# A change to a kernel

A Trainium2 kernel in Tile for eight cores. Each change is traced through the code before it is run; then its result is given, and at the end why.

## The inputs

From the reference program:

~~~python
kernel_name = 'mk_xattn_ffn_d1_seqx_r8_0a059a'
~~~

The reference program's inputs, by name, type and shape, before any split over the cores:

~~~text
x: bfloat16 [4, 256, 256]
ctx_1024: bfloat16 [4, 256, 128]
L0_xattn_in_proj_w: bfloat16 [256, 128]
L0_xattn_conv_w: bfloat16 [256, 4]
L0_xattn_conv_b: bfloat16 [256]
L0_xattn_x_proj_w: bfloat16 [40, 256]
L0_xattn_dt_proj_w: bfloat16 [256, 8]
L0_xattn_dt_proj_b: bfloat16 [256]
L0_xattn_A_log: bfloat16 [256, 16]
L0_xattn_D: bfloat16 [256]
L0_ffn_Wg: bfloat16 [256, 8]
L0_ffn_w1: bfloat16 [8, 256, 1024]
L0_ffn_w2: bfloat16 [8, 1024, 256]
~~~

## The kernel

This version passes the check below.

~~~python
from concourse import mybir
import concourse.bass as bass
ALU = mybir.AluOpType
ACT = mybir.ActivationFunctionType
ENG = mybir.EngineType
BF = mybir.dt.bfloat16
F32 = mybir.dt.float32
RG = [list(range(8))]
AX = mybir.AxisListType.X
def input_shard_spec():
    batch = ("core_a", "core_b")
    return {
        "x": (batch, None, None),
        "ctx_1024": (batch, None, None),
        "L0_xattn_dt_proj_w": ("hbm", None),
        "L0_xattn_dt_proj_b": ("hbm",),
        "L0_xattn_A_log": ("hbm", None),
        "L0_xattn_D": ("hbm",),
        "L0_ffn_w1": (("core_a", "core_b", "hbm"), None, None),
        "L0_ffn_w2": (("core_a", "core_b", "hbm"), None, None),
    }
NCH = 2
CAP = 320.0
EPS = 1e-5
CHUNKS = [(0, 64, 8), (64, 64, 8), (128, 128, 4)]
GROUPS = [(0, 0), (0, 8), (1, 0), (1, 8), (2, 0), (2, 4), (2, 8), (2, 12)]
def kernel(tc, ins, outs):
    nc = tc.nc
    with tc.sbuf_pool(name="sb", bufs=1) as sb, tc.sbuf_pool(name="wk", bufs=2) as wk, tc.psum_pool(name="ps", bufs=1) as ps:
        ev01 = sb.tile([128, 2, 8, 64], BF, name="ev01")
        ev2 = sb.tile([128, 8, 128], BF, name="ev2")
        widths = [128, 64, 64]
        red = [sb.tile([128, 8, n], BF, name=f"red{i}") for i, n in enumerate(widths)]
        fin = [sb.tile([128, 8, n], BF, name=f"fin{i}") for i, n in enumerate(widths)]
        with tc.collective(replica_groups=RG, shared_outs=[t[:] for t in [ev01, ev2] + red + fin], sems=9) as cc:
            with tc.manual_schedule(engines={ENG.PE, ENG.DVE, ENG.Activation, ENG.Pool, ENG.SP}):
                body(tc, nc, ins, outs[0], sb, wk, ps, cc, ev01, ev2, red, fin)
def body(tc, nc, ins, out, sb, wk, ps, cc, ev01, ev2, red, fin):
    x, ctx = ins["x"], ins["ctx_1024"]
    V, S, T, P = nc.vector, nc.scalar, nc.tensor, nc.gpsimd
    ident = sb.tile([128, 128], BF, name="ident")
    ones = sb.tile([128, 256], BF, name="ones")
    V.memset(ones[:], 1.0)
    P.affine_select(out=ident[:], in_=ones[:, 0:128], compare_op=ALU.is_equal, fill=0.0, base=0, pattern=[[-1, 128]], channel_multiplier=1)
    ctx_sb = sb.tile([128, 2, 128], BF, name="ctx_sb")
    nc.sync.dma_start(out=ctx_sb[:], in_=ctx[0].rearrange("(t p) d -> p t d", p=128))
    ip = sb.tile([128, 2, 128], BF, name="ip")
    nc.scalar.dma_start(out=ip[:], in_=ins["L0_xattn_in_proj_w"].rearrange("(t p) d -> p t d", p=128))
    cw = sb.tile([128, 2, 4], BF, name="cw")
    nc.scalar.dma_start(out=cw[:], in_=ins["L0_xattn_conv_w"].rearrange("(t p) k -> p t k", p=128))
    al = sb.tile([128, 16], BF, name="al")
    nc.sync.dma_start(out=al[:], in_=ins["L0_xattn_A_log"][:, :])
    xf = sb.tile([128, 2, 256], BF, name="xf")
    nc.sync.dma_start(out=xf[:], in_=x[0].rearrange("(t p) d -> p t d", p=128))
    xp = sb.tile([40, 256], BF, name="xp")
    nc.sync.dma_start(out=xp[:], in_=ins["L0_xattn_x_proj_w"][:, :])
    cb = sb.tile([128, 2], BF, name="cb")
    nc.sync.dma_start(out=cb[:], in_=ins["L0_xattn_conv_b"].rearrange("(t p) -> p t", p=128))
    dtw = sb.tile([128, 8], BF, name="dtw")
    nc.sync.dma_start(out=dtw[:], in_=ins["L0_xattn_dt_proj_w"][:, :])
    dtb = sb.tile([128, 1], BF, name="dtb")
    nc.sync.dma_start(out=dtb[:], in_=ins["L0_xattn_dt_proj_b"].rearrange("(p o) -> p o", o=1))
    w1 = sb.tile([128, 2, 1024], BF, name="w1")
    nc.sync.dma_start(out=w1[:], in_=ins["L0_ffn_w1"][0].rearrange("(t p) f -> p t f", p=128))
    dv = sb.tile([128, 1], BF, name="dv")
    nc.sync.dma_start(out=dv[:], in_=ins["L0_xattn_D"].rearrange("(p o) -> p o", o=1))
    wg = sb.tile([128, 2, 8], BF, name="wg")
    nc.sync.dma_start(out=wg[:], in_=ins["L0_ffn_Wg"].rearrange("(t p) k -> p t k", p=128))
    w2 = sb.tile([128, 8, 256], BF, name="w2")
    nc.sync.dma_start(out=w2[:], in_=ins["L0_ffn_w2"][0].rearrange("(t p) d -> p t d", p=128))
    S.preload_act_table_set("natural_log_exp_and_others")
    an = sb.tile([128, 16], BF, name="an")
    S.activation(an[:], al[:], ACT.Exp)
    S.preload_act_table_set("silu_and_others")
    wps = ps.tile([128, 256], F32, name="wps", tag="y", bufs=1)
    def keep_busy(n):
        for _ in range(n):
            T.matmul(wps[:], ones[:, 0:128], ones[:], start=True, stop=True)
    pidt = nc.tensor.partition_id()
    keep_busy(4)
    pid = nc.vector.partition_id()
    cwf = sb.tile([128, 8], F32, name="cwf")
    dg = sb.tile([128, 8, 128], BF, name="dg")
    cen = sb.tile([128, 128], BF, name="cen")
    V.memset(cen[:], 1.0 / 256)
    ncen = sb.tile([128, 128], BF, name="ncen")
    V.memset(ncen[:], -1.0 / 256)
    xin = sb.tile([128, 2, 4 + 256], BF, name="xin")
    V.memset(xin[:, :, 0:4], 0.0)
    wgx = sb.tile([128, 2, 9], BF, name="wgx")
    V.memset(wgx[:], 1.0 / 256)
    epsc = sb.tile([128, 2], F32, name="epsc")
    V.memset(epsc[:, 0:1], EPS)
    V.memset(epsc[:, 1:2], -0.5)
    onesf = sb.tile([128, 4 * NCH], F32, name="onesf")
    V.memset(onesf[:], 1.0)
    zb = sb.tile([128, 248], BF, name="zb")
    P.memset(zb[:], 1.0)
    P.affine_select(out=zb[:], in_=zb[:], compare_op=ALU.is_ge, fill=0.0, base=1920, pattern=[[-16, 248]], channel_multiplier=1)
    P.affine_select(out=zb[:], in_=zb[:], compare_op=ALU.is_ge, fill=0.0, base=15 - 1920, pattern=[[16, 248]], channel_multiplier=-1)
    ust = sb.tile([128, 128], BF, name="ust")
    P.affine_select(out=ust[:], in_=ones[:, 0:128], compare_op=ALU.is_gt, fill=0.0, base=0, pattern=[[1, 128]], channel_multiplier=-1)
    dA, db, hh = [], [], []
    for s, (_, w, _) in enumerate(CHUNKS):
        dA.append(sb.tile([128, 16, w + 2], F32, name=f"dA{s}"))
        db.append(sb.tile([128, 16, w + 2], BF, name=f"db{s}"))
        hh.append(sb.tile([128, 16, w + 2], BF, name=f"hh{s}"))
        P.memset(dA[s][:, :, 0:2], 0.0)
        P.memset(db[s][:, :, 0:2], 0.0)
    sel = sb.tile([128, 128, 16], BF, name="sel")
    selA = sb.tile([128, 128, 16], BF, name="selA")
    idw = ident[:].unsqueeze(2).broadcast_to([128, 128, 16])
    idc = sb.tile([128, 128], BF, name="idc")
    V.tensor_tensor(idc[:], ident[:], cen[:], op=ALU.subtract)
    pt = ps.tile([128, 256], BF, name="pt", tag="pre", bufs=2)
    for t in range(2):
        T.transpose(pt[:, t * 128:(t + 1) * 128], ctx_sb[:, t, :], ident[:])
    cT = sb.tile([128, 256], BF, name="cT")
    V.tensor_copy(cT[:], pt[:])
    pip = ps.tile([128, 256], BF, name="pip", tag="pre", bufs=2)
    for t in range(2):
        T.transpose(pip[:, t * 128:(t + 1) * 128], ip[:, t, :], ident[:])
    V.tensor_copy(cwf[:], cw[:].rearrange("p t k -> p (t k)"))
    ipT = sb.tile([128, 256], BF, name="ipT")
    V.tensor_copy(ipT[:], pip[:])
    keep_busy(1)
    pxi = [ps.tile([128, 256], F32, name=f"pxi{t}", tag="bc", bufs=3) for t in range(2)]
    for t in range(2):
        T.matmul(pxi[t][:], ipT[:, t * 128:(t + 1) * 128], cT[:], start=True, stop=True)
    for i in range(4):
        V.tensor_scalar(dg[:, i, :], ident[:], cwf[:, i:i + 1], None, op0=ALU.mult)
    S.copy(xin[:, 1, 4:], pxi[1][:])
    V.tensor_copy(xin[:, 0, 4:], pxi[0][:])
    for i in range(4, 8):
        V.tensor_scalar(dg[:, i, :], ident[:], cwf[:, i:i + 1], None, op0=ALU.mult)
    px = ps.tile([128, 2, 40], BF, name="px", tag="pre", bufs=2)
    for t in range(2):
        T.transpose(px[:, t, :], xp[:, t * 128:(t + 1) * 128], ident[0:40, 0:40])
    pd = ps.tile([8, 128], BF, name="pd", tag="pre", bufs=2)
    T.transpose(pd[:], dtw[:], ident[:])
    xr = sb.tile([128, 256], BF, name="xr")
    V.tensor_copy(xr[:].unsqueeze(1), xf[:, bass.ds(pid % 2, 1), :])
    st = sb.tile([128, 6], F32, name="st")
    V.bn_stats(st[:], xr[:])
    mv = sb.tile([128, 2], F32, name="mv")
    V.bn_aggr(mv[:], st[:])
    zr = sb.tile([128, 1], F32, name="zr")
    zm = sb.tile([128, 1], F32, name="zm")
    P.tensor_tensor(zr[:], mv[:, 1:2], epsc[:, 0:1], op=ALU.add)
    P.tensor_tensor(zr[:], zr[:], epsc[:, 1:2], op=ALU.pow)
    dtT = sb.tile([8, 128], BF, name="dtT")
    V.tensor_copy(dtT[:], pd[:])
    pu = [ps.tile([128, 256], F32, name=f"pu{t}", tag="out", bufs=2) for t in range(2)]
    u = sb.tile([128, 2, 256], BF, name="u")
    wdt = sb.tile([128, 2, 128], BF, name="wdt")
    sz = sb.tile([128, 256], F32, name="sz")
    xpr = sb.tile([128, 2, 2, 8, 16], BF, name="xpr")
    pdt = ps.tile([128, 2, 128], F32, name="pdt", tag="bc", bufs=3)
    for t in range(2):
        for k in range(4):
            T.matmul(pu[t][:], dg[:, t * 4 + k, :], xin[:, t, k + 1:k + 257], start=(k == 0), stop=(k == 3))
        S.activation(u[:, t, :], pu[t][:], ACT.Silu, bias=cb[:, t:t + 1])
        if t == 0:
            for t_ in range(2):
                T.matmul(pdt[:, t_, :], xp[0:8, t_ * 128:(t_ + 1) * 128], dtT[:], start=True, stop=True)
    V.scalar_tensor_tensor(zm[:], mv[:, 0:1], -1.0, zr[:], op0=ALU.mult, op1=ALU.mult)
    for t in range(2):
        V.tensor_copy(xpr[:, t], px[:, t, 8:40].rearrange("p (j n) -> p j n", j=2).unsqueeze(2).broadcast_to([128, 2, 8, 16]))
    V.tensor_copy(wdt[:], pdt[:])
    S.activation(sz[:], xr[:], ACT.Silu, scale=zr[:], bias=zm[:])
    S.preload_act_table_set("natural_log_exp_and_others")
    V.tensor_tensor(selA[:], idw, an[:].unsqueeze(1).broadcast_to([128, 128, 16]), op=ALU.mult)
    pxt = ps.tile([128, 256], BF, name="pxt", tag="pre", bufs=2)
    for t in range(2):
        T.transpose(pxt[:, t * 128:(t + 1) * 128], xf[:, t, bass.ds((pidt % 2) * 128, 128)], ident[:])
    xT = sb.tile([128, 256], BF, name="xT")
    pdl = ps.tile([128, 256], F32, name="pdl", tag="out", bufs=2)
    for t in range(2):
        T.matmul(pdl[:], wdt[:, t, :], u[:, t, :], start=(t == 0), stop=(t == 1))
    pbc = ps.tile([128, 2, 256], F32, name="pbc", tag="bc", bufs=3)
    for j in range(2):
        for t in range(2):
            T.matmul(pbc[:, j, :], xpr[:, t, j].rearrange("p a n -> p (a n)"), u[:, t, :], start=(t == 0), stop=(t == 1))
    dtbf = sb.tile([128, 1], F32, name="dtbf")
    V.tensor_copy(dtbf[:], dtb[:])
    vb = sb.tile([128, 256], F32, name="vb")
    dl = sb.tile([128, 256], BF, name="dl")
    du = sb.tile([128, 256], BF, name="du")
    uo = sb.tile([128, 256], BF, name="uo")
    bc = sb.tile([128, 2, 256], BF, name="bc")
    def half(c):
        return slice(c * 128, (c + 1) * 128)
    def delta_v(c):
        V.tensor_scalar(vb[:, half(c)], pdl[:, half(c)], dtbf[:], 30.0, op0=ALU.add, op1=ALU.min)
    def delta_s(c):
        S.activation(vb[:, half(c)], vb[:, half(c)], ACT.Exp)
        S.activation(vb[:, half(c)], vb[:, half(c)], ACT.Ln, bias=1.0)
    def delta_u(c):
        V.scalar_tensor_tensor(dl[:, half(c)], pdl[:, half(c)], dtbf[:], vb[:, half(c)], op0=ALU.add, op1=ALU.max)
        V.tensor_tensor(du[:, half(c)], dl[:, half(c)], uo[:, half(c)], op=ALU.mult)
    delta_v(0)
    delta_s(0)
    V.tensor_copy(uo[:].unsqueeze(1), u[:, bass.ds(pid % 2, 1), :])
    V.tensor_copy(bc[:, 0, :], pbc[:, 0, :])
    V.tensor_copy(sel[:], idw)
    keep_busy(2)
    delta_u(0)
    dd = sb.tile([128, 128], BF, name="dd")
    dvf = sb.tile([128, 1], F32, name="dvf")
    x2 = [sb.tile([128, 128], BF, name=f"x2_{c}") for c in range(NCH)]
    pys, hcs, pdus = {}, {}, {}
    def gr(g):
        s, t0 = GROUPS[g]
        l0, w, nt = CHUNKS[s]
        return s, t0, nt, l0, w
    def bc_dA(g):
        s, t0, nt, l0, w = gr(g)
        pdb = ps.tile([128, nt, w], F32, name="pdb", tag="bc", bufs=3)
        for t in range(t0, t0 + nt):
            T.matmul(pdb[:, t - t0, :], selA[:, t * 8:(t + 1) * 8, :].rearrange("p e n -> p (e n)"), dl[:, l0:l0 + w], start=True, stop=True)
        return pdb
    def ex_dA(g, pdb):
        s, t0, nt, l0, w = gr(g)
        S.activation(dA[s][:, t0:t0 + nt, 2:], pdb[:], ACT.Exp, scale=-1.0)
    def bc_du(g):
        s, t0, nt, l0, w = gr(g)
        pdu = ps.tile([128, nt, w], F32, name="pdu", tag="bc", bufs=3)
        for t in range(t0, t0 + nt):
            T.matmul(pdu[:, t - t0, :], sel[:, t * 8:(t + 1) * 8, :].rearrange("p e n -> p (e n)"), du[:, l0:l0 + w], start=True, stop=True)
        pdus[g] = pdu
    def ev_du(g):
        s, t0, nt, l0, w = gr(g)
        d = wk.tile([128, nt, w], BF, name="dub", bufs=3)
        S.copy(d[:], pdus[g][:])
        pdus[g] = d
    def bm(g):
        s, t0, nt, l0, w = gr(g)
        V.tensor_tensor(db[s][:, t0:t0 + nt, 2:], pdus[g][:], bc[:, 0, l0:l0 + w].unsqueeze(1).broadcast_to([128, nt, w]), op=ALU.mult)
    def scan(g):
        s, t0, nt, l0, w = gr(g)
        r = slice(t0, t0 + nt)
        if s:
            wp = CHUNKS[s - 1][1] + 2
            V.tensor_copy(db[s][:, r, 1:2], hh[s - 1][:, r, wp - 1:wp])
        V.tensor_tensor_scan(hh[s][:, r, :].rearrange("p t l -> p (t l)"), dA[s][:, r, :].rearrange("p t l -> p (t l)"), db[s][:, r, :].rearrange("p t l -> p (t l)"), 0.0, ALU.mult, ALU.add)
    def cm(g, eng):
        s, t0, nt, l0, w = gr(g)
        hc = wk.tile([128, nt, w], BF, name="hc", bufs=3)
        eng.tensor_tensor(hc[:], hh[s][:, t0:t0 + nt, 2:], bc[:, 1, l0:l0 + w].unsqueeze(1).broadcast_to([128, nt, w]), op=ALU.mult)
        hcs[g] = hc
    def ysum(g):
        s, t0, nt, l0, w = gr(g)
        if t0 == 0:
            pys[s] = ps.tile([128, w], F32, name="py", tag="y", bufs=1)
            T.matmul(pys[s][:], dd[:], uo[:, l0:l0 + w], start=True, stop=False)
        for t in range(t0, t0 + nt):
            T.matmul(pys[s][:], zb[:, 120 - 8 * t:248 - 8 * t], hcs[g][:, t - t0, :], start=False, stop=(t == 15))
    every = [ev01[:, 0], ev01[:, 1], ev2[:]]
    def finish_x2(s):
        l0, w, _ = CHUNKS[s]
        xs = x2[l0 // 128][:, l0 % 128:l0 % 128 + w]
        ym = wk.tile([128, w], F32, name="ym")
        V.tensor_tensor(ym[:], pys[s][:], sz[:, l0:l0 + w], op=ALU.mult)
        V.tensor_tensor(xs, ym[:], xT[:, l0:l0 + w], op=ALU.add)
        inc = cc.remote_dma_broadcast_einops(every[s], xs, remote_sem=cc.sems[s], repeat="R p f -> S p R f")
        cc.wait_inc(cc.sems[s], inc, acquire=[every[s]])
    w1c = sb.tile([128, 2, 1024], BF, name="w1c")
    def center(t, q):
        pc = ps.tile([128, 512], F32, name="pc", tag="pre", bufs=2)
        T.matmul(pc[:], idc[:], w1[:, t, q * 512:(q + 1) * 512], start=True, stop=False)
        T.matmul(pc[:], ncen[:], w1[:, 1 - t, q * 512:(q + 1) * 512], start=False, stop=True)
        S.copy(w1c[:, t, q * 512:(q + 1) * 512], pc[:])
    hs = [sb.tile([128, 8, 4, 128], BF, name=f"hs{c}") for c in range(NCH)]
    ct = [sb.tile([128, 4, 256], BF, name=f"ct{c}") for c in range(NCH)]
    def rhs(s, t):
        return every[s].rearrange("p (b t) l -> p t b l", t=2)[:, t]
    def relu(dst, src, eng):
        if eng == "A":
            S.activation(dst, src, ACT.Relu)
        else:
            V.tensor_scalar(dst, src, 0.0, None, op0=ALU.max)
    def up01(s, fp, eng="A"):
        ph = ps.tile([128, 2, 4, 64], F32, name="ph", tag="pre", bufs=2)
        for j in range(2):
            f = 2 * fp + j
            for t in range(2):
                T.matmul(ph[:, j], w1c[:, t, f * 128:(f + 1) * 128], rhs(s, t), start=(t == 0), stop=(t == 1))
        relu(hs[0][:, 2 * fp:2 * fp + 2, :, s * 64:(s + 1) * 64], ph[:], eng)
    def up2(f, eng="A"):
        ph = ps.tile([128, 4, 128], F32, name="ph", tag="pre", bufs=2)
        for t in range(2):
            T.matmul(ph[:], w1c[:, t, f * 128:(f + 1) * 128], rhs(2, t), start=(t == 0), stop=(t == 1))
        relu(hs[1][:, f], ph[:], eng)
    def down(c, b, po):
        for f in range(8):
            T.matmul(po[:, b % 2, :], hs[c][:, f, b, :], w2[:, f, :], start=(f == 0), stop=(f == 7))
    maskall = sb.tile([128, 4, NCH], F32, name="maskall")
    gall = sb.tile([128, 4, NCH], F32, name="gall")
    sq01 = sb.tile([128, 8, 128], BF, name="sq01")
    sq2 = sb.tile([128, 8, 128], BF, name="sq2")
    def route(c):
        pr = ps.tile([128, 4, 10], F32, name="pr", tag="y", bufs=1)
        for b in range(4):
            for t in range(2):
                if c:
                    T.matmul(pr[:, b, 0:9], ev2[:, 2 * b + t, :], wgx[:, t, :], start=(t == 0), stop=(t == 1))
                else:
                    for s in range(2):
                        T.matmul(pr[s * 64:(s + 1) * 64, b, 0:9], ev01[:, s, 2 * b + t, :], wgx[:, t, :], start=(t == 0), stop=(t == 1))
            for t in range(2):
                T.matmul(pr[:, b, 9:10], (sq2 if c else sq01)[:, 2 * b + t, :], cen[:, 0:1], start=(t == 0), stop=(t == 1))
        yield
        rt = wk.tile([128, 4, 10], F32, name="rt")
        V.tensor_copy(rt[:], pr[:])
        var = wk.tile([128, 4, 1], F32, name="var")
        V.tensor_tensor(var[:], rt[:, :, 8:9], rt[:, :, 8:9], op=ALU.mult)
        V.tensor_tensor(var[:], rt[:, :, 9:10], var[:], op=ALU.subtract)
        V.tensor_scalar(var[:], var[:], 0.0, EPS, op0=ALU.max, op1=ALU.add)
        yield
        rstd = wk.tile([128, 4, 1], F32, name="rstd")
        S.activation(rstd[:], var[:], ACT.Ln)
        yield
        S.activation(rstd[:], rstd[:], ACT.Exp, scale=-0.5)
        yield
        lg = wk.tile([128, 4, 8], F32, name="lg")
        V.tensor_tensor(lg[:], rt[:, :, 0:8], rstd[:].broadcast_to([128, 4, 8]), op=ALU.mult)
        mx = wk.tile([128, 4, 8], F32, name="mx")
        for b in range(4):
            V.max(mx[:, b, :], lg[:, b, :])
        ex = wk.tile([128, 4, 8], F32, name="ex")
        V.tensor_tensor(ex[:], lg[:], mx[:, :, 0:1].broadcast_to([128, 4, 8]), op=ALU.subtract)
        V.tensor_tensor(maskall[:, :, c:c + 1], lg[:, :, bass.ds(pid, 1)], mx[:, :, 1:2], op=ALU.is_ge)
        yield
        S.activation(ex[:], ex[:], ACT.Exp)
        yield
        sm = wk.tile([128, 4], F32, name="sm")
        V.tensor_reduce(sm[:], ex[:], AX, ALU.add)
        g1 = wk.tile([128, 4, 1], F32, name="g1")
        V.tensor_tensor(g1[:], ex[:, :, bass.ds(pid, 1)], rstd[:], op=ALU.mult)
        V.reciprocal(sm[:], sm[:])
        V.tensor_tensor(g1[:], g1[:], maskall[:, :, c:c + 1], op=ALU.mult)
        V.tensor_tensor(gall[:, :, c:c + 1], g1[:], sm[:].unsqueeze(2), op=ALU.mult)
        yield
    gf = sb.tile([128, 4, NCH], F32, name="gf")
    def capacity():
        mflat = maskall[:].rearrange("p b c -> p (b c)")
        cum = sb.tile([128, 4 * NCH], F32, name="cum")
        V.tensor_tensor_scan(cum[:], onesf[:], mflat, 0.0, ALU.mult, ALU.add)
        mb = sb.tile([128, 4 * NCH], BF, name="mb")
        V.tensor_copy(mb[:], mflat)
        cb2 = sb.tile([128, 4 * NCH], BF, name="cb2")
        V.tensor_tensor(cb2[:], cum[:], mflat, op=ALU.subtract)
        pp = ps.tile([128, 4 * NCH], F32, name="pp", tag="y", bufs=1)
        T.matmul(pp[:], ust[:], mb[:], start=True, stop=False)
        T.matmul(pp[:], ones[:, 0:128], cb2[:], start=False, stop=True)
        V.scalar_tensor_tensor(gf[:].rearrange("p b c -> p (b c)"), pp[:], CAP, gall[:].rearrange("p b c -> p (b c)"), op0=ALU.is_lt, op1=ALU.mult)
    b0 = bc_dA(0)
    ex_dA(0, b0)
    bc_du(0)
    b1 = bc_dA(1)
    ex_dA(1, b1)
    bm(0)
    V.tensor_copy(bc[:, 1, :], pbc[:, 1, :])
    bc_du(1)
    bm(1)
    b2 = bc_dA(2)
    ex_dA(2, b2)
    scan(0)
    bc_du(2)
    V.tensor_copy(dvf[:], dv[:])
    V.tensor_scalar(dd[:], ident[:], dvf[:], None, op0=ALU.mult)
    V.tensor_copy(xT[:], pxt[:])
    center(0, 0)
    cm(0, P)
    scan(1)
    b3 = bc_dA(3)
    ex_dA(3, b3)
    center(1, 0)
    ysum(0)
    cm(1, V)
    bm(2)
    center(0, 1)
    ysum(1)
    finish_x2(0)
    center(1, 1)
    bc_du(3)
    pg = ps.tile([128, 2, 8], F32, name="pg", tag="pre", bufs=2)
    for t in range(2):
        T.matmul(pg[:, t, :], idc[:], wg[:, t, :], start=True, stop=False)
        T.matmul(pg[:, t, :], ncen[:], wg[:, 1 - t, :], start=False, stop=True)
    S.copy(wgx[:, :, 0:8], pg[:])
    delta_v(1)
    delta_s(1)
    scan(2)
    cm(2, P)
    delta_u(1)
    bm(3)
    scan(3)
    up01(0, 0)
    b4 = bc_dA(4)
    ex_dA(4, b4)
    bc_du(4)
    up01(0, 1)
    up01(0, 2)
    ysum(2)
    bc5 = bc_dA(5)
    cm(3, V)
    bm(4)
    up01(0, 3)
    ex_dA(5, bc5)
    ysum(3)
    finish_x2(1)
    P.tensor_tensor(sq01[:, :, 0:64], ev01[:, 0], ev01[:, 0], op=ALU.mult)
    scan(4)
    cm(4, P)
    bc_du(5)
    ev_du(5)
    bm(5)
    scan(5)
    P.tensor_tensor(sq01[:, :, 64:128], ev01[:, 1], ev01[:, 1], op=ALU.mult)
    b6 = bc_dA(6)
    ex_dA(6, b6)
    bc_du(6)
    ev_du(6)
    bm(6)
    cm(5, P)
    up01(1, 0)
    up01(1, 1)
    r0 = route(0)
    next(r0)
    b7 = bc_dA(7)
    ex_dA(7, b7)
    bc_du(7)
    scan(6)
    cm(6, P)
    next(r0)
    next(r0)
    ysum(4)
    up01(1, 2)
    next(r0)
    bm(7)
    scan(7)
    up01(1, 3)
    ysum(5)
    po = ps.tile([128, 2, 256], F32, name="po", tag="out", bufs=2)
    down(0, 0, po)
    ysum(6)
    cm(7, V)
    down(0, 1, po)
    S.copy(ct[0][:, 0:2, :], po[:])
    next(r0)
    next(r0)
    ysum(7)
    finish_x2(2)
    po = ps.tile([128, 2, 256], F32, name="po", tag="out", bufs=2)
    down(0, 2, po)
    down(0, 3, po)
    S.copy(ct[0][:, 2:4, :], po[:])
    next(r0)
    V.tensor_tensor(sq2[:], ev2[:], ev2[:], op=ALU.mult)
    up2(0)
    up2(1)
    r1 = route(1)
    next(r1)
    next(r1)
    up2(2)
    next(r1)
    up2(3)
    next(r1)
    up2(4)
    next(r1)
    up2(5)
    next(r1)
    up2(6)
    next(r1)
    up2(7)
    cs = [sb.tile([128, 8, 128], BF, name=f"cs{c}") for c in range(NCH)]
    NQ = 3
    pieces = [(0, [0, 1, 2, 3]), (1, [0, 1]), (1, [2, 3])]
    def block(i):
        c, bs = pieces[i]
        return cs[c][:, 2 * bs[0]:2 * bs[-1] + 2, :].rearrange("p a d -> p (a d)").rearrange("p (s f) -> p s f", s=8)
    def send(i):
        inc = cc.remote_dma_broadcast_einops(red[i][:], block(i), remote_sem=cc.sems[3 + i], rearrange="R p S f -> S p R f")
        cc.wait_inc(cc.sems[3 + i], inc, acquire=[red[i][:]])
    def gate(c, b, src, eng):
        dst = cs[c][:, 2 * b:2 * b + 2, :].rearrange("p a d -> p (a d)")
        if eng == "A":
            S.activation(dst, src, ACT.Copy, scale=gf[:, b, c:c + 1])
        else:
            V.tensor_scalar(dst, src, gf[:, b, c:c + 1], None, op0=ALU.mult)
    def total(i):
        c, bs = pieces[i]
        n = 32 * len(bs)
        pf = ps.tile([128, n], F32, name="pf", tag="y", bufs=1)
        if len(bs) == 4:
            T.matmul(pf[:], x2[c][:], ident[:], start=True, stop=False)
        else:
            T.matmul(pf[:], ev2[:, bass.ds(pidt // 2 + 2 * bs[0], 1), :].rearrange("p o l -> p (o l)"), ident[:, bass.ds((pidt % 2) * n, n)], start=True, stop=False)
        for r in range(8):
            T.matmul(pf[:], ident[:], red[i][:, r, :], start=False, stop=(r == 7))
        fo = sb.tile([128, n], BF, name=f"fo{i}")
        V.tensor_copy(fo[:], pf[:])
        inc = cc.remote_dma_broadcast_einops(fin[i][:], fo[:], remote_sem=cc.sems[3 + NQ + i], repeat="R p f -> S p R f")
        cc.wait_inc(cc.sems[3 + NQ + i], inc, acquire=[fin[i][:]])
        nc.sync.dma_start(
            out=out[bs[0]:bs[-1] + 1, c * 128:(c + 1) * 128, :].rearrange("b l d -> l b d"),
            in_=fin[i][:].rearrange("p r f -> p (r f)").rearrange("p (b d) -> p b d", d=256),
        )
    po = ps.tile([128, 2, 256], F32, name="po", tag="out", bufs=2)
    down(1, 0, po)
    capacity()
    for b in range(4):
        gate(0, b, ct[0][:, b, :], "V")
    send(0)
    down(1, 1, po)
    gate(1, 0, po[:, 0, :], "V")
    gate(1, 1, po[:, 1, :], "A")
    send(1)
    po = ps.tile([128, 2, 256], F32, name="po", tag="out", bufs=2)
    down(1, 2, po)
    total(0)
    down(1, 3, po)
    gate(1, 2, po[:, 0, :], "V")
    gate(1, 3, po[:, 1, :], "A")
    send(2)
    total(1)
    total(2)
~~~

## The check

Each version is built for the chip and then run in the instruction-level simulator with its race detector on. The run must end, and the outputs must be finite and agree with the reference within bounds. A version can fail by a data race, a semaphore race, a deadlock, NaN or inf, wrong values, a read of memory that it has not written, or a refusal by the build. The simulator fills memory that was never written with NaN and refuses most reads of bytes that still belong to an earlier tile. Tile gives a tile its slot at its first write; tiles of one tag take their slots in the order in which the code first writes them, while other ready work may be reordered; a deadlock over slots is found when the kernel is built.

## Change 1, to the kernel above

~~~diff
--- before.py
+++ after.py
@@ -41,6 +41,8 @@
     ident = sb.tile([128, 128], BF, name="ident")
     ones = sb.tile([128, 256], BF, name="ones")
     V.memset(ones[:], 1.0)
+    ee = sb.tile([128, 16], F32, name="ee")
+    V.memset(ee[:], 2.718281828459045)
     P.affine_select(out=ident[:], in_=ones[:, 0:128], compare_op=ALU.is_equal, fill=0.0, base=0, pattern=[[-1, 128]], channel_multiplier=1)
     ctx_sb = sb.tile([128, 2, 128], BF, name="ctx_sb")
     nc.sync.dma_start(out=ctx_sb[:], in_=ctx[0].rearrange("(t p) d -> p t d", p=128))
@@ -68,9 +70,6 @@
     nc.sync.dma_start(out=wg[:], in_=ins["L0_ffn_Wg"].rearrange("(t p) k -> p t k", p=128))
     w2 = sb.tile([128, 8, 256], BF, name="w2")
     nc.sync.dma_start(out=w2[:], in_=ins["L0_ffn_w2"][0].rearrange("(t p) d -> p t d", p=128))
-    S.preload_act_table_set("natural_log_exp_and_others")
-    an = sb.tile([128, 16], BF, name="an")
-    S.activation(an[:], al[:], ACT.Exp)
     S.preload_act_table_set("silu_and_others")
     wps = ps.tile([128, 256], F32, name="wps", tag="y", bufs=1)
     def keep_busy(n):
@@ -94,6 +93,7 @@
     V.memset(epsc[:, 1:2], -0.5)
     onesf = sb.tile([128, 4 * NCH], F32, name="onesf")
     V.memset(onesf[:], 1.0)
+    an = sb.tile([128, 16], BF, name="an")
     zb = sb.tile([128, 248], BF, name="zb")
     P.memset(zb[:], 1.0)
     P.affine_select(out=zb[:], in_=zb[:], compare_op=ALU.is_ge, fill=0.0, base=1920, pattern=[[-16, 248]], channel_multiplier=1)
@@ -105,13 +105,16 @@
         dA.append(sb.tile([128, 16, w + 2], F32, name=f"dA{s}"))
         db.append(sb.tile([128, 16, w + 2], BF, name=f"db{s}"))
         hh.append(sb.tile([128, 16, w + 2], BF, name=f"hh{s}"))
-        P.memset(dA[s][:, :, 0:2], 0.0)
-        P.memset(db[s][:, :, 0:2], 0.0)
+    P.tensor_tensor(an[:], ee[:], al[:], op=ALU.pow)
     sel = sb.tile([128, 128, 16], BF, name="sel")
     selA = sb.tile([128, 128, 16], BF, name="selA")
     idw = ident[:].unsqueeze(2).broadcast_to([128, 128, 16])
+    for q in range(2):
+        r = slice(64 * q, 64 * q + 64)
+        P.tensor_tensor(selA[:, r], idw[:, r], an[:].unsqueeze(1).broadcast_to([128, 64, 16]), op=ALU.mult)
     idc = sb.tile([128, 128], BF, name="idc")
     V.tensor_tensor(idc[:], ident[:], cen[:], op=ALU.subtract)
+    V.tensor_copy(sel[:, 0:64], idw[:, 0:64])
     pt = ps.tile([128, 256], BF, name="pt", tag="pre", bufs=2)
     for t in range(2):
         T.transpose(pt[:, t * 128:(t + 1) * 128], ctx_sb[:, t, :], ident[:])
@@ -123,21 +126,42 @@
     V.tensor_copy(cwf[:], cw[:].rearrange("p t k -> p (t k)"))
     ipT = sb.tile([128, 256], BF, name="ipT")
     V.tensor_copy(ipT[:], pip[:])
-    keep_busy(1)
+    keep_busy(2)
     pxi = [ps.tile([128, 256], F32, name=f"pxi{t}", tag="bc", bufs=3) for t in range(2)]
     for t in range(2):
         T.matmul(pxi[t][:], ipT[:, t * 128:(t + 1) * 128], cT[:], start=True, stop=True)
     for i in range(4):
         V.tensor_scalar(dg[:, i, :], ident[:], cwf[:, i:i + 1], None, op0=ALU.mult)
+    V.tensor_copy(xin[:, 0, 4:], pxi[0][:])
+    for i in range(4, 6):
+        S.activation(dg[:, i, :], ident[:], ACT.Copy, scale=cwf[:, i:i + 1])
     S.copy(xin[:, 1, 4:], pxi[1][:])
-    V.tensor_copy(xin[:, 0, 4:], pxi[0][:])
-    for i in range(4, 8):
+    for i in range(6, 8):
         V.tensor_scalar(dg[:, i, :], ident[:], cwf[:, i:i + 1], None, op0=ALU.mult)
     px = ps.tile([128, 2, 40], BF, name="px", tag="pre", bufs=2)
     for t in range(2):
         T.transpose(px[:, t, :], xp[:, t * 128:(t + 1) * 128], ident[0:40, 0:40])
     pd = ps.tile([8, 128], BF, name="pd", tag="pre", bufs=2)
     T.transpose(pd[:], dtw[:], ident[:])
+    keep_busy(1)
+    dtT = sb.tile([8, 128], BF, name="dtT")
+    V.tensor_copy(dtT[:], pd[:])
+    pu = [ps.tile([128, 256], F32, name=f"pu{t}", tag="out", bufs=2) for t in range(2)]
+    u = sb.tile([128, 2, 256], BF, name="u")
+    wdt = sb.tile([128, 2, 128], BF, name="wdt")
+    xpr = sb.tile([128, 2, 2, 8, 16], BF, name="xpr")
+    pdt = ps.tile([128, 2, 128], F32, name="pdt", tag="bc", bufs=3)
+    for t in range(2):
+        for k in range(4):
+            T.matmul(pu[t][:], dg[:, t * 4 + k, :], xin[:, t, k + 1:k + 257], start=(k == 0), stop=(k == 3))
+        S.activation(u[:, t, :], pu[t][:], ACT.Silu, bias=cb[:, t:t + 1])
+    for t in range(2):
+        T.matmul(pdt[:, t, :], xp[0:8, t * 128:(t + 1) * 128], dtT[:], start=True, stop=True)
+    S.preload_act_table_set("natural_log_exp_and_others")
+    for t in range(2):
+        V.tensor_copy(xpr[:, t], px[:, t, 8:40].rearrange("p (j n) -> p j n", j=2).unsqueeze(2).broadcast_to([128, 2, 8, 16]))
+    V.tensor_copy(wdt[:], pdt[:])
+    keep_busy(2)
     xr = sb.tile([128, 256], BF, name="xr")
     V.tensor_copy(xr[:].unsqueeze(1), xf[:, bass.ds(pid % 2, 1), :])
     st = sb.tile([128, 6], F32, name="st")
@@ -145,31 +169,8 @@
     mv = sb.tile([128, 2], F32, name="mv")
     V.bn_aggr(mv[:], st[:])
     zr = sb.tile([128, 1], F32, name="zr")
-    zm = sb.tile([128, 1], F32, name="zm")
-    P.tensor_tensor(zr[:], mv[:, 1:2], epsc[:, 0:1], op=ALU.add)
-    P.tensor_tensor(zr[:], zr[:], epsc[:, 1:2], op=ALU.pow)
-    dtT = sb.tile([8, 128], BF, name="dtT")
-    V.tensor_copy(dtT[:], pd[:])
-    pu = [ps.tile([128, 256], F32, name=f"pu{t}", tag="out", bufs=2) for t in range(2)]
-    u = sb.tile([128, 2, 256], BF, name="u")
-    wdt = sb.tile([128, 2, 128], BF, name="wdt")
+    zn = sb.tile([128, 256], F32, name="zn")
     sz = sb.tile([128, 256], F32, name="sz")
-    xpr = sb.tile([128, 2, 2, 8, 16], BF, name="xpr")
-    pdt = ps.tile([128, 2, 128], F32, name="pdt", tag="bc", bufs=3)
-    for t in range(2):
-        for k in range(4):
-            T.matmul(pu[t][:], dg[:, t * 4 + k, :], xin[:, t, k + 1:k + 257], start=(k == 0), stop=(k == 3))
-        S.activation(u[:, t, :], pu[t][:], ACT.Silu, bias=cb[:, t:t + 1])
-        if t == 0:
-            for t_ in range(2):
-                T.matmul(pdt[:, t_, :], xp[0:8, t_ * 128:(t_ + 1) * 128], dtT[:], start=True, stop=True)
-    V.scalar_tensor_tensor(zm[:], mv[:, 0:1], -1.0, zr[:], op0=ALU.mult, op1=ALU.mult)
-    for t in range(2):
-        V.tensor_copy(xpr[:, t], px[:, t, 8:40].rearrange("p (j n) -> p j n", j=2).unsqueeze(2).broadcast_to([128, 2, 8, 16]))
-    V.tensor_copy(wdt[:], pdt[:])
-    S.activation(sz[:], xr[:], ACT.Silu, scale=zr[:], bias=zm[:])
-    S.preload_act_table_set("natural_log_exp_and_others")
-    V.tensor_tensor(selA[:], idw, an[:].unsqueeze(1).broadcast_to([128, 128, 16]), op=ALU.mult)
     pxt = ps.tile([128, 256], BF, name="pxt", tag="pre", bufs=2)
     for t in range(2):
         T.transpose(pxt[:, t * 128:(t + 1) * 128], xf[:, t, bass.ds((pidt % 2) * 128, 128)], ident[:])
@@ -183,6 +184,13 @@
             T.matmul(pbc[:, j, :], xpr[:, t, j].rearrange("p a n -> p (a n)"), u[:, t, :], start=(t == 0), stop=(t == 1))
     dtbf = sb.tile([128, 1], F32, name="dtbf")
     V.tensor_copy(dtbf[:], dtb[:])
+    V.tensor_copy(sel[:, 64:128], idw[:, 64:128])
+    for s in range(3):
+        P.memset(dA[s][:, :, 0:2], 0.0)
+        P.memset(db[s][:, :, 0:2], 0.0)
+    P.tensor_tensor(zr[:], mv[:, 1:2], epsc[:, 0:1], op=ALU.add)
+    P.tensor_tensor(zr[:], zr[:], epsc[:, 1:2], op=ALU.pow)
+    P.tensor_scalar(zn[:], xr[:], mv[:, 0:1], zr[:], op0=ALU.subtract, op1=ALU.mult)
     vb = sb.tile([128, 256], F32, name="vb")
     dl = sb.tile([128, 256], BF, name="dl")
     du = sb.tile([128, 256], BF, name="du")
@@ -202,8 +210,7 @@
     delta_s(0)
     V.tensor_copy(uo[:].unsqueeze(1), u[:, bass.ds(pid % 2, 1), :])
     V.tensor_copy(bc[:, 0, :], pbc[:, 0, :])
-    V.tensor_copy(sel[:], idw)
-    keep_busy(2)
+    keep_busy(4)
     delta_u(0)
     dd = sb.tile([128, 128], BF, name="dd")
     dvf = sb.tile([128, 1], F32, name="dvf")
@@ -245,7 +252,7 @@
         V.tensor_tensor_scan(hh[s][:, r, :].rearrange("p t l -> p (t l)"), dA[s][:, r, :].rearrange("p t l -> p (t l)"), db[s][:, r, :].rearrange("p t l -> p (t l)"), 0.0, ALU.mult, ALU.add)
     def cm(g, eng):
         s, t0, nt, l0, w = gr(g)
-        hc = wk.tile([128, nt, w], BF, name="hc", bufs=3)
+        hc = wk.tile([128, nt, w], BF, name="hc", bufs=4)
         eng.tensor_tensor(hc[:], hh[s][:, t0:t0 + nt, 2:], bc[:, 1, l0:l0 + w].unsqueeze(1).broadcast_to([128, nt, w]), op=ALU.mult)
         hcs[g] = hc
     def ysum(g):
@@ -299,7 +306,7 @@
     sq01 = sb.tile([128, 8, 128], BF, name="sq01")
     sq2 = sb.tile([128, 8, 128], BF, name="sq2")
     def route(c):
-        pr = ps.tile([128, 4, 10], F32, name="pr", tag="y", bufs=1)
+        pr = ps.tile([128, 4, 10], F32, name="pr", tag="out", bufs=2)
         for b in range(4):
             for t in range(2):
                 if c:
@@ -360,30 +367,34 @@
     b1 = bc_dA(1)
     ex_dA(1, b1)
     bm(0)
+    scan(0)
+    bc_du(1)
+    b2 = bc_dA(2)
     V.tensor_copy(bc[:, 1, :], pbc[:, 1, :])
-    bc_du(1)
     bm(1)
-    b2 = bc_dA(2)
+    S.activation(sz[:], zn[:], ACT.Exp, scale=-1.0)
+    S.activation(sz[:], sz[:], ACT.Ln, bias=1.0)
+    S.activation(sz[:], sz[:], ACT.Exp, scale=-1.0)
+    bc_du(2)
+    scan(1)
+    cm(0, P)
+    P.tensor_tensor(sz[:], sz[:], zn[:], op=ALU.mult)
     ex_dA(2, b2)
-    scan(0)
-    bc_du(2)
     V.tensor_copy(dvf[:], dv[:])
     V.tensor_scalar(dd[:], ident[:], dvf[:], None, op0=ALU.mult)
     V.tensor_copy(xT[:], pxt[:])
     center(0, 0)
-    cm(0, P)
-    scan(1)
     b3 = bc_dA(3)
     ex_dA(3, b3)
     center(1, 0)
     ysum(0)
     cm(1, V)
     bm(2)
+    ysum(1)
+    bc_du(3)
     center(0, 1)
-    ysum(1)
     finish_x2(0)
     center(1, 1)
-    bc_du(3)
     pg = ps.tile([128, 2, 8], F32, name="pg", tag="pre", bufs=2)
     for t in range(2):
         T.matmul(pg[:, t, :], idc[:], wg[:, t, :], start=True, stop=False)
@@ -396,62 +407,62 @@
     delta_u(1)
     bm(3)
     scan(3)
+    P.tensor_tensor(sq01[:, :, 0:64], ev01[:, 0], ev01[:, 0], op=ALU.mult)
     up01(0, 0)
     b4 = bc_dA(4)
     ex_dA(4, b4)
     bc_du(4)
     up01(0, 1)
+    ysum(2)
     up01(0, 2)
-    ysum(2)
-    bc5 = bc_dA(5)
+    b5 = bc_dA(5)
     cm(3, V)
     bm(4)
     up01(0, 3)
-    ex_dA(5, bc5)
+    ex_dA(5, b5)
     ysum(3)
     finish_x2(1)
-    P.tensor_tensor(sq01[:, :, 0:64], ev01[:, 0], ev01[:, 0], op=ALU.mult)
     scan(4)
-    cm(4, P)
     bc_du(5)
     ev_du(5)
     bm(5)
     scan(5)
-    P.tensor_tensor(sq01[:, :, 64:128], ev01[:, 1], ev01[:, 1], op=ALU.mult)
     b6 = bc_dA(6)
     ex_dA(6, b6)
     bc_du(6)
     ev_du(6)
     bm(6)
+    P.tensor_tensor(sq01[:, :, 64:128], ev01[:, 1], ev01[:, 1], op=ALU.mult)
+    cm(4, P)
     cm(5, P)
     up01(1, 0)
     up01(1, 1)
-    r0 = route(0)
-    next(r0)
     b7 = bc_dA(7)
     ex_dA(7, b7)
     bc_du(7)
     scan(6)
     cm(6, P)
-    next(r0)
-    next(r0)
-    ysum(4)
     up01(1, 2)
-    next(r0)
     bm(7)
     scan(7)
     up01(1, 3)
-    ysum(5)
+    r0 = route(0)
+    next(r0)
+    ysum(4)
     po = ps.tile([128, 2, 256], F32, name="po", tag="out", bufs=2)
     down(0, 0, po)
+    ysum(5)
     ysum(6)
     cm(7, V)
+    next(r0)
+    next(r0)
+    ysum(7)
+    finish_x2(2)
     down(0, 1, po)
     S.copy(ct[0][:, 0:2, :], po[:])
     next(r0)
     next(r0)
-    ysum(7)
-    finish_x2(2)
+    next(r0)
     po = ps.tile([128, 2, 256], F32, name="po", tag="out", bufs=2)
     down(0, 2, po)
     down(0, 3, po)
@@ -463,16 +474,16 @@
     r1 = route(1)
     next(r1)
     next(r1)
-    up2(2)
+    up2(2, "V")
     next(r1)
     up2(3)
     next(r1)
+    next(r1)
     up2(4)
     next(r1)
-    up2(5)
+    up2(5, "V")
     next(r1)
     up2(6)
-    next(r1)
     up2(7)
     cs = [sb.tile([128, 8, 128], BF, name=f"cs{c}") for c in range(NCH)]
     NQ = 3
@@ -519,10 +530,10 @@
     send(1)
     po = ps.tile([128, 2, 256], F32, name="po", tag="out", bufs=2)
     down(1, 2, po)
-    total(0)
     down(1, 3, po)
     gate(1, 2, po[:, 0, :], "V")
     gate(1, 3, po[:, 1, :], "A")
     send(2)
+    total(0)
     total(1)
     total(2)
~~~

### Trace

1. The diff, hunk by hunk.
 - Setup: adds `ee` [128,16] F32 filled with e. Removes the natural-log table preload and the ACT `Exp` that made `an`.
 - `an` is re-declared later and written by `P.tensor_tensor(an[:], ee[:], al[:], op=ALU.pow)`. The `dA`/`db` memsets move later.
 - `selA` is built on Pool in two halves; `sel` on DVE in two halves.
 - `dg` 4 and 5 move to ACT; the `xin` copies are reordered; the `keep_busy` counts change.
 - The `pu`, `u`, `pdt`, `xpr`, `wdt` block moves up (tags `out`, `bc`). `zm` and the Silu of `sz` go.
 - `zn` is added on Pool; `sz` becomes three ACT steps and a Pool multiply.
 - `hc` bufs go from 3 to 4; `pr` moves from tag `y` to tag `out`.
 - Main sequence: `scan(0)`, `scan(1)`, `cm`, `ysum`, `bc_du`, `sq01`, `route` and `total(0)` are reordered; `up2(2)` and `up2(5)` use DVE.

2. `an`. `ee` is written by `V.memset(ee[:], 2.718281828459045)` and `al` by its DMA, both in code before the pow. e raised to `al` equals exp(`al`), and the result rounds to bf16 as before. The operands are SBUF only, so Pool may read them. The old lines computed the same in ACT; nothing else reads `an` except `selA`. The mixed F32 and BF inputs are the one new combination, and the printed code gives no line against it: the Trainium skill says the ordinary Pool elementwise path computes in fp32.

3. `selA` and `sel`. For q = 0, r = 0:64; for q = 1, r = 64:128, so all 128 columns of `selA` are written. `idw[:, r]` is [128,64,16], as is the broadcast `an`. `sel` gets 0:64 and then 64:128. First reads are `bc_dA(0)` (t = 0..7, columns 0:64) and `bc_du(0)`, later in code. `ident` comes from `affine_select` before both. Covered.

4. Are the tables right for ACT? The order is: preload silu, Copy for `dg` 4 and 5, copy of `xin`, Silu for t = 0 and 1, preload natural log/exp. No Silu is left after that preload, since `S.activation(sz[:], xr[:], ACT.Silu, ...)` is gone. Copy with a [128,1] F32 scale is the form that `gate` uses. The Trainium skill says that cheap functions such as copy and relu sit in every set. `dg` 0..3 and 6..7 stay on DVE, so 0..7 are all written before the `pu` matmuls.

5. `zn` and `sz`. `xr`, `mv` and `zr` are written before `P.tensor_scalar(zn[:], xr[:], mv[:, 0:1], zr[:], ...)`, and both scalars are F32. `zn` = (x − mean)·rstd. Then Exp(−z), Ln(1 + that), Exp(−that) gives sigmoid(z), and the Pool multiply by `zn` gives silu(z). Can Exp overflow? A row of 256 normalised values has magnitude at most about 16, and exp(16) is about 9e6, finite. ACT and Pool access `sz` in alternation, and Tile adds the semaphores. The first reader is `finish_x2(0)`, after the multiply. Values agree.

6. The memsets of `dA` and `db` columns 0:2 precede `ex_dA(0)`, `bm(0)` and `scan(0)` in code; the later `db[s][:, r, 1:2]` carry copies come after them. `scan(0)` needs columns 0..65 of t = 0..7: memset, `ex_dA(0)` and `bm(0)` all precede it. `scan(1)` needs `ex_dA(1)` and `bm(1)`, both before it. No NaN read.

7. Tag `bc`, three slots. `pxi0`, `pxi1` and `pdt` fill them; both `pxi` are read by the `xin` copies and `pdt` by the `wdt` copy. `pbc` then stays live until `V.tensor_copy(bc[:, 1, :], pbc[:, 1, :])`, which now follows `bc_dA(2)`. Is there a fourth live tile?
 - At `b0`: `pbc`, `b0`. At `bc_du(0)`: `pbc`, `pdu0`. At `b1`: `pbc`, `pdu0`, `b1`, three.
 - `ex_dA(1)` and `bm(0)` free two. `bc_du(1)`: `pbc`, `pdu1`. `b2`: `pbc`, `pdu1`, `b2`, exactly three.
 - The `pbc` copy and `bm(1)` then free two before `bc_du(2)`.
 Under strict rotation `b1` would wait for `pbc`; DVE reaches that copy through `bm(0)` and `scan(0)`, which need only `b0` and `pdu0`. No cycle either way. Later: `b3` with `pdu2`; `bc_du(3)` after `bm(2)`; `b5` with `pdu4`; each later one finds a slot. Closed.

8. Tag `out`, two slots: `pu0`, `pu1`, `pdl`, `pr0`, `po`, `po`, `pr1`, `po`, `po`. `pdl` is last read by `delta_u(1)`, well before `route(0)`. `pr0` and the first `po` are live together, two. The second `po` follows the `rt` copy in the second `next(r0)` and the `S.copy` to `ct[0][:, 0:2]`. `pr1` follows the second `ct[0]` copy at most; the third `po` follows `rt` of r1; the fourth finds `pr1` long released. No wait points forward.

9. Tag `y`, one slot: `wps` (last written by `keep_busy(4)`), then `py` for s = 0, 1, 2, `pp` and three `pf`. `ysum(2)` comes after `finish_x2(0)`, `ysum(4)` after `finish_x2(1)`, `capacity` after `finish_x2(2)`. With `pr` gone from this tag, `ysum(4)` has one predecessor less. Tag `pre`: `px` is freed by the `xpr` copies and `pd` by `dtT` before `pxt`; `pxt` is freed by `xT` before `center(0, 0)`. Both close.

10. `hc`, four slots. `cm(4)`, `cm(5)`, `cm(6)` and `cm(7)` reuse the slots of 0, 1, 2 and 3, whose `ysum(0)` to `ysum(3)` all stand earlier in code. With three slots `cm(7)` would reuse that of `cm(4)`; with `cm(4)`, `cm(5)`, `cm(6)` now all ahead of `ysum(4)`, and `ysum(3)` before them, four is more than enough.

11. Generators. `route` has seven yields. r0: one after the start, two after `cm(7, V)`, three after the first `ct[0]` copy, one after the second: 7. r1: 2, 1, 2, 1, 1: 7. So `gall` and `maskall` are fully written before `capacity()`, and no `StopIteration` arises.

12. `sq01[:, :, 0:64]` moves ahead of `up01(0, 0)`, but `finish_x2(0)` with `acquire=[every[s]]` is earlier. Pool holds no unfinished work that chunk 0 of any core needs: `cm(0, P)` and the `sz` multiply precede it. The second half follows `finish_x2(1)`. `route(0)` starts after both halves, and after `wgx`. No cross-core cycle.

13. `total(0)` after `send(2)`: `send(2)` needs `gf`, `down(1, 2)` and `down(1, 3)`, none of which need `total(0)`. Every core keeps the same order, and semaphore indices 3+i and 6+i are unchanged. `up2(2, "V")` reads one PSUM input into bf16 SBUF, a legal DVE form.

14. SBUF growth is about 2 KiB per partition (`zn`, one `hc` slot, `ee`), small. The riskiest new access is the late read of `pbc`; it closes at three live `bc` tiles, freed by the copy right after `b2`. The remaining doubt is the Pool pow and `tensor_scalar` operands. The forecast is a pass.

Verdict before the run: it passes the check (chance of passing: 87 in 100).

### Result

The version passed the check.

## Why change 1 passed

A near version deadlocked:

~~~text
concourse.bass_interp.DeadlockException: Deadlock detected!
Tile py_408 (needed by I-409, InstMatmult from kernel.py::262) is waiting for a slot of tag 'y' of pool 'ps' (bufs=1); all of that tag's slots are held by wps_149.
If the tiles on a line above must be live at the same time, raise bufs= for their tag or give some of them another tag.
Core 0, ins I-410, InstMatmult from kernel.py::264 deadlocked waiting for instruction I-409, InstMatmult from kernel.py::262 to start in instruction I-410
Core 0, ins I-411, InstMatmult from kernel.py::264 deadlocked waiting for instruction I-410, InstMatmult from kernel.py::264 to start in instruction I-411
[cut]
~~~

From that version to this one:

~~~diff
--- before.py
+++ after.py
@@ -253,5 +253,5 @@
     def cm(g, eng):
         s, t0, nt, l0, w = gr(g)
-        hc = wk.tile([128, nt, w], BF, name="hc", bufs=3)
+        hc = wk.tile([128, nt, w], BF, name="hc", bufs=4)
         eng.tensor_tensor(hc[:], hh[s][:, t0:t0 + nt, 2:], bc[:, 1, l0:l0 + w].unsqueeze(1).broadcast_to([128, nt, w]), op=ALU.mult)
         hcs[g] = hc
@@ -307,5 +307,5 @@
     sq2 = sb.tile([128, 8, 128], BF, name="sq2")
     def route(c):
-        pr = ps.tile([128, 4, 10], F32, name="pr", tag="y", bufs=1)
+        pr = ps.tile([128, 4, 10], F32, name="pr", tag="out", bufs=2)
         for b in range(4):
             for t in range(2):
@@ -391,5 +391,4 @@
     cm(1, V)
     bm(2)
-    keep_busy(1)
     ysum(1)
     bc_du(3)
~~~

The tightest place is tag `y`, which has `bufs=1`. `wps` takes that slot, and every `keep_busy` matmul writes `wps`, so the slot becomes free only after the last `keep_busy` in code. `py` takes it at its first write, in `ysum(0)`: `T.matmul(pys[s][:], dd[:], uo[:, l0:l0 + w], start=True, stop=False)`. In this version the `keep_busy` calls have counts 4, 2, 1, 2 and 4. The last, `keep_busy(4)`, stands before `delta_u(0)`, and so ahead of `ysum(0)`. `py` therefore waits only for work that stands ahead of it in the code.

The near version had `keep_busy(1)` between `bm(2)` and `ysum(1)`, after `ysum(0)`. `py_408` then waited for the slot held by `wps_149`, while the last user of `wps_149` was a TensorE matmul that stands behind the waiting I-409. The message names both tiles, tag `y` and `bufs=1`. It does not print the late matmul, so that link comes from the code. In the printed lines I-410 waits for I-409 to start, and I-411 waits for I-410. Deleting `keep_busy(1)` ends this cycle; the `hc` and `pr` hunks do not touch `wps`.

The deciding rule comes from the code and the message: where `manual_schedule` fixes an engine's order, a one-slot tag cannot pass to a new tile while the old one still has a use behind the new tile's first write on that engine. The build finds this, so no program reaches a chip.

The trace in hindsight. Step 9 decided it: "`wps` (last written by `keep_busy(4)`), then `py`" is the order that prevents the near version's deadlock. It did not say that a `keep_busy` after the first write of `py` in `ysum(0)` would close a cycle. Recounts agree: three live `bc` tiles at `b2`, seven yields against seven `next` calls for each of `r0` and `r1`, and about 2 KiB of SBUF growth. Step 2 left the mixed-dtype Pool `pow` open, and step 14 the Pool `tensor_scalar` operands. The pass settles both for the build and simulator; on a chip they are not run.

To carry over. When filler matmuls and accumulations share a one-slot PSUM tag and a change reorders them, check that the filler tile's last write stands before the next tile's first write. Where `manual_schedule` fixes the TensorE order, a single late filler call keeps the slot and deadlocks the build.
